# A change to a kernel

A Trainium2 kernel in raw Bass. Each change is traced through the code before it is run; then its result is given, and at the end why.

## The inputs

From the reference program:

~~~python
kernel_name = 'mk_decoder_postln_d1_seqx_r2_c5ebb8'
~~~

The reference program's inputs, by name, type and shape:

~~~text
x: float32 [16, 512, 512]
ctx_1024: float32 [16, 77, 512]
mask_BxSxS2_bk0: bool [16, 512, 77]
L0_attn_W_q: float32 [512, 512]
L0_attn_W_k: float32 [512, 512]
L0_attn_W_v: float32 [512, 512]
L0_attn_W_o: float32 [512, 512]
L0_attn_beta_param: float32 [16]
L0_xattn_Wq: float32 [512, 512]
L0_xattn_bq: float32 [512]
L0_xattn_Wk: float32 [512, 512]
L0_xattn_bk: float32 [512]
L0_xattn_Wv: float32 [512, 512]
L0_xattn_bv: float32 [512]
L0_xattn_Wo: float32 [512, 512]
L0_xattn_bo: float32 [512]
L0_ffn_w_gate: float32 [1536, 512]
L0_ffn_w_up: float32 [1536, 512]
L0_ffn_w_down: float32 [512, 1536]
~~~

## The kernel

This version passes the check below. Parts that the changes do not touch are left out, as marked.

~~~python
from contextlib import ExitStack
import concourse.bass as bass
from concourse import mybir
F32 = mybir.dt.float32
F32R = mybir.dt.float32r
BF16 = mybir.dt.bfloat16
I16 = mybir.dt.int16
U16 = mybir.dt.uint16
U8 = mybir.dt.uint8
I32 = mybir.dt.int32
ALU = mybir.AluOpType
ACT = mybir.ActivationFunctionType
AX = mybir.AxisListType.X
RMAX = bass.bass_isa.ReduceOp.max
P = 128
D = 512
# ... lines 17 to 46 left out
        @block.sync
        def _(sp):
            for n, (src, hi, lo) in enumerate(jobs):
                if n >= 2:
                    sp.wait_ge(lo_done, n - 1)
                sp.dma_start(raw[:, n % 2, :, :], src).then_inc(loaded[n % 2], 16)
                if n == 1:
                    prefetch(sp)
        @block.scalar
        def _(act):
            for n, (src, hi, lo) in enumerate(jobs):
                act.wait_ge(loaded[n % 2], 16 * (n // 2 + 1))
                nc.scalar.activation(hi[:, :, :], raw[:, n % 2, :, :], ACT.Copy).then_inc(hi_done, 1)
        @block.vector
        def _(dve):
            for n, (src, hi, lo) in enumerate(jobs):
                dve.wait_ge(hi_done, n + 1)
                nc.vector.tensor_tensor(lo[:, :, :], raw[:, n % 2, :, :], hi[:, :, :], ALU.subtract).then_inc(lo_done, 1)
def self_phase(nc, ident, identb, x, x_t, x1, w, beta, NB):
    K = D // P
    H = 16
    HW = D // H
    HG = P // HW
    S = P // 2
    MW = HW + 1
    SCALE = HW ** -0.5
    with ExitStack() as ctx:
        def sb(name, shape, dt=F32):
            return ctx.enter_context(nc.sbuf_tensor("a_" + name, shape, dt))
        def ps(name, shape):
            return ctx.enter_context(nc.psum_tensor("a_" + name, shape, F32))
        def sem(name):
            return nc.alloc_semaphore("a_" + name)
        wq, wk, wv, wo = ((sb(f"w{n}_hi", [P, K, D], F32R), sb(f"w{n}_lo", [P, K, D], F32R)) for n in "qkvo")
        x_in = sb("x_in", [P, K, TB])
        x_loaded = sem("x_loaded")
        def fetch_x(sp, c):
            sp.dma_start(x_in[:, :, :], x_t[bass.ds(c, 1), :, :, :].rearrange("b k p t -> p (b k) t")).then_inc(x_loaded, 16)
        split_weights_stage(nc, [(src, hi, lo) for src, (hi, lo) in zip(w, (wq, wk, wv, wo))], "aw", lambda sp: fetch_x(sp, 0))
        xt = [(sb(f"xt_hi{u}", [P, K, TB], F32R), sb(f"xt_lo{u}", [P, K, TB], F32R)) for u in range(2)]
        q_t = [sb(f"q_t{u}", [P, K, TB]) for u in range(2)]
        k_t = [sb(f"k_t{u}", [P, K, TB]) for u in range(2)]
        v_n = [sb(f"v_n{u}", [P, 4, H, MW]) for u in range(2)]
# ... lines 90 to 96 stand in the diff
        gain = sb("gain", [P, 2, H])
        beta_b, ones_v = sb("beta_b", [P, H]), sb("ones_v", [P, H])
        tri = sb("tri", [P, P], BF16)
        causal = sb("causal", [P, S], BF16)
        top, top_t = sb("top", [P, HG, HW]), sb("top_t", [P, K, P])
        lane, minus, ones = sb("lane", [P, K]), sb("minus", [P, K]), sb("ones", [P, S])
        p_t = sb("p_t", [P, 2, HG, K * S])
        a_rec = sb("a_rec", [P, H])
        att = sb("att", [P, 2, D])
        o_hi, o_lo = sb("o_hi", [P, K, P], F32R), sb("o_lo", [P, K, P], F32R)
        y = sb("y", [P, 2, D])
        st, mv, var = sb("st", [P, 2, 6]), sb("mv", [P, 2, 2]), sb("var", [P, 2, 1])
        rstd, half = sb("rstd", [P, 2, 1]), sb("half", [P, 1])
        ring = ps("ring", [P, 2, 512])
        score = ps("score", [P, HG, 512])
        mem = ps("mem", [P, 2, 512])
        names = """beta_loaded pool_consts beta_exp consts_done x_hi_done x_lo_done proj_mm proj_out f_exped f_floored feat_done
                   scored topped top_turned top_moved flipped exped exp_seen masked mixed a_recd a_done a_added
                   sk_turned sk_moved mem_read m_gained m_recd m_done delta_done mem_written m_updated m_reset
                   o_turned o_hi_done o_lo_done y_mm y_done stats aggr var_done powed normed stats_seen update_seen write_seen""".split()
        s = {n: sem(n) for n in names}
        r_loaded = [sem(f"r_loaded{u}") for u in range(2)]
        stored = [sem(f"stored{u}") for u in range(2)]
        N = 4 * NB
        ITEMS = [(kind, f) for f in range(K) for kind in "qk"] + [("v", t) for t in range(4)]
        NI = len(ITEMS)
# ... lines 123 to 128 stand in the diff
                for j, use in enumerate(uses):
                    gone = (first and t == 0 and use in ("o", "y")) or (last and (use not in ("o", "y", "sk") or (use == "sk" and t == 3)))
                    out.append((t, use, (6 * t + j) % 2, gone))
            return out
        def ring_before(t, use, first, last):
            uses = ring_uses(first, last)
            at = next(n for n, u in enumerate(uses) if u[0] == t and u[1] == use)
            bank = uses[at][2]
            for n in range(at - 1, -1, -1):
                if uses[n][2] == bank and not uses[n][3]:
                    return 0, uses[n][0], uses[n][1]
            if first:
                return (0, -1, NI - 1) if bank == 1 else (0, -1, "sk")
            for u in reversed(ring_uses(False, False)):
                if u[2] == bank:
                    return -1, u[0], u[1]
        block = ctx.enter_context(nc.Block())
        def blocks(eng, emit):
            emit(0, 0, True, False, True)
            with eng.Fori(0, (NB - 4) // 2) as i:
                emit(i * 2 + 1, 1, False, False, True)
                emit(i * 2 + 2, 0, False, False, True)
            emit(NB - 3, 1, False, False, True)
            emit(NB - 2, 0, False, False, False)
            emit(NB - 1, 1, False, True, False)
        @block.sync
        def _(sp):
            sp.dma_start(beta_b[:, :], beta).then_inc(s["beta_loaded"], 16)
            def load_x(c):
                sp.wait_ge(s["x_lo_done"], c * 4)
                fetch_x(sp, c)
            def load_residual(n, b, t):
                wait(sp, stored[t % 2], b * 32 + 16 * (t // 2))
                sp.dma_start(y[:, t % 2, :], x[bass.ds(b, 1), :, t, :].rearrange("b p d -> p (b d)")).then_inc(r_loaded[t % 2], 16)
            def store(n, b, t):
                sp.wait_ge(s["normed"], n + 1)
                sp.dma_start(x1[bass.ds(b, 1), :, t, :].rearrange("b p d -> p (b d)"), y[:, t % 2, :]).then_inc(stored[t % 2], 16)
            load_x(1)
            def emit(b, u, first, last, more):
                for t in range(4):
                    if t == 0 and more:
                        load_x(b + 2)
                    if t >= 2:
                        store(b * 4 + t - 2, b, t - 2)
                    elif not first:
                        store(b * 4 + t - 2, b - 1, t + 2)
                    load_residual(b * 4 + t, b, t)
            blocks(sp, emit)
            store(N - 2, NB - 1, 2)
            store(N - 1, NB - 1, 3)
            for u in range(2):
                sp.wait_ge(stored[u], 16 * 2 * NB)
        @block.tensor
        def _(pe):
            def ring_free(b, t, use, first, last):
                back, bt, before = ring_before(t, use, first, last)
                c = b + back
                if before == "sk":
                    pe.wait_ge(s["sk_moved"], c * 4 + bt + 2)
                elif before == "o":
                    pe.wait_ge(s["o_lo_done"], c * 4 + bt)
                elif before == "y":
                    pe.wait_ge(s["y_done"], c * 4 + bt)
                else:
                    pe.wait_ge(s["proj_out"], (c if bt < 0 else c + 1) * NI + before + 1)
            def project(c, u, i, bank):
                kind, f = ITEMS[i]
                if i == 0:
                    pe.wait_ge(s["x_lo_done"], c * 4 + 4)
                out = ring[:, bank, :]
                xt_hi, xt_lo = xt[u]
                cols = slice(f * P, (f + 1) * P)
                for k in range(K):
                    if kind == "v":
                        parts = ((xt_hi[:, k, cols], wv[0][:, k, :]), (xt_lo[:, k, cols], wv[0][:, k, :]), (xt_hi[:, k, cols], wv[1][:, k, :]))
                    else:
                        hi, lo = wq if kind == "q" else wk
                        parts = ((hi[:, k, cols], xt_hi[:, k, :]), (hi[:, k, cols], xt_lo[:, k, :]), (lo[:, k, cols], xt_hi[:, k, :]))
                    for m, (a, r) in enumerate(parts):
                        mm = nc.tensor.matmul(out, a, r, start=(k == 0 and m == 0), stop=(k == K - 1 and m == 2))
                mm.then_inc(s["proj_mm"], 1)
            def read_memory(n, g, c, t):
                if g == 0:
                    pe.wait_ge(s["feat_done"], n * 2 + 2)
                    if t == 0:
                        pe.wait_ge(s["m_reset"], c + 1)
                wait(pe, s["m_updated"], n * 2 + g)
                cols = slice((1 - g) * S, (2 - g) * S)
# ... lines 217 to 224 stand in the diff
                if g == 0:
                    pe.wait_ge(s["sk_moved"], n + 1)
                pe.sem_inc(s["write_seen"], 1)
# ... lines 228 to 236 stand in the diff
                wait(pe, s["a_done"], n)
                for h in range(HG):
                    nc.tensor.matmul(score[:, h, 0:K * S], identb[:, :], causal[:, :].unsqueeze(1).broadcast_to([P, K, S]),
                                     start=True, stop=False, skip_group_check=True)
                for f in range(K):
                    for g in range(2):
                        cols = slice(t * P + (1 - g) * S, t * P + (2 - g) * S)
                        for h in range(HG):
                            rows = slice(h * HW, (h + 1) * HW)
                            mm = nc.tensor.matmul(score[g * S:(g + 1) * S, h, f * S:(f + 1) * S], q_t[u][rows, f, cols], k_t[u][rows, f, cols],
                                                  start=False, stop=(f == K - 1), skip_group_check=True)
                mm.then_inc(s["scored"], 1)
            def turn_top(n):
                pe.wait_ge(s["topped"], n + 1)
                nc.tensor.transpose(score[:, 0, K * S:K * S + P], top[:, :, :].rearrange("p h w -> p (h w)"), ident[:, :]).then_inc(s["top_turned"], 1)
            def flipped_scores(n, u, t):
                pe.wait_ge(s["top_moved"], n + 1)
                for f in range(K):
                    for g in range(2):
                        cols = slice(t * P + (1 - g) * S, t * P + (2 - g) * S)
                        for h in range(HG):
                            rows = slice(h * HW, (h + 1) * HW)
                            nc.tensor.matmul(score[(1 - g) * S:(2 - g) * S, h, (K + f) * S:(K + f + 1) * S], k_t[u][rows, f, cols], q_t[u][rows, f, cols],
                                             start=(f == 0), stop=False, skip_group_check=True)
                for g in range(2):
                    for h in range(HG):
                        rows = slice(h * HW, (h + 1) * HW)
                        mm = nc.tensor.matmul(score[(1 - g) * S:(2 - g) * S, h, K * S:2 * K * S], ones[rows, :],
                                              top_t[rows, :, g * S:(g + 1) * S], start=False, stop=True, skip_group_check=True)
                mm.then_inc(s["flipped"], 1)
            def attend(n, c, u, t):
# ... lines 268 to 274 stand in the diff
                                              start=(head % 8 == 0), stop=(head % 8 == 7), skip_group_check=True)
                mm.then_inc(s["mixed"], 1)
            def turn_sk(n, r, bank):
                pe.wait_ge(s["feat_done"], n * 2 + 2)
                for f in range(K):
                    mm = nc.tensor.transpose(ring[:, bank, f * P:(f + 1) * P], feat[:, r, f, 1, :], ident[:, :])
                mm.then_inc(s["sk_turned"], 1)
            def turn_o(n, r, bank):
                pe.wait_ge(s["a_added"], n * 2 + 2)
                for k in range(K):
                    mm = nc.tensor.transpose(ring[:, bank, k * P:(k + 1) * P], att[:, r, k * P:(k + 1) * P], ident[:, :])
                mm.then_inc(s["o_turned"], 1)
            def project_o(n, bank):
                pe.wait_ge(s["o_lo_done"], n + 1)
                for k in range(K):
                    for m, (o, a) in enumerate(((o_hi, wo[0]), (o_lo, wo[0]), (o_hi, wo[1]))):
                        mm = nc.tensor.matmul(ring[:, bank, :], o[:, k, :], a[:, k, :], start=(k == 0 and m == 0), stop=(k == K - 1 and m == 2))
                mm.then_inc(s["y_mm"], 1)
            for i in range(NI):
                if i >= 2:
                    pe.wait_ge(s["proj_out"], i - 1)
                project(0, 0, i, i % 2)
            pe.wait_ge(s["pool_consts"], CONSTS_POOL)
            pe.wait_ge(s["consts_done"], CONSTS_DVE)
            pe.wait_ge(s["proj_out"], NI - 1)
            turn_sk(0, 0, 0)
            scores(0, 0, 0)
            def emit(b, u, first, last, more):
                for t in range(4):
                    n = b * 4 + t
                    r = t % 2
                    def item(i):
                        if not last:
                            ring_free(b, t, i, first, last)
                            project(b + 1, 1 - u, i, (6 * t + USES[t].index(i)) % 2)
                    read_memory(n, 0, b, t)
                    if not (first and t == 0):
                        ring_free(b, t, "o", first, last)
                        turn_o(n - 1, 1 - r, 6 * t % 2)
                    turn_top(n)
                    item(PER * t)
                    write_memory(n, 0)
                    flipped_scores(n, u, t)
                    if not (first and t == 0):
# ... lines 319 to 336 left out
        def _(act):
# ... lines 338 to 344 left out
            def item_out(c, u, i, bank):
# ... lines 346 to 348 left out
                if kind == "v":
                    ins = nc.scalar.activation(v_n[u][:, f, :, 0:HW], src.rearrange("p (h w) -> p h w", h=H), ACT.Copy)
                else:
                    ins = nc.scalar.activation((q_t if kind == "q" else k_t)[u][:, f, :], src, ACT.Copy)
                ins.then_inc(s["proj_out"], 1)
# ... lines 354 to 359 left out
            def exp(n):
                act.wait_ge(s["flipped"], n + 1)
                wait(act, s["mixed"], n)
                for g in range(2):
                    rows = slice((1 - g) * S, (2 - g) * S)
                    nc.scalar.activation(p_t[rows, g, :, :], score[rows, :, K * S:2 * K * S], ACT.Exp, scale=SCALE).then_inc(s["exped"], 1)
            def sk_out(n, bank):
                act.wait_ge(s["sk_turned"], n + 1)
                wait(act, s["mem_written"], n * 2)
                nc.scalar.activation(sk_n[:, :], ring[:, bank, :], ACT.Copy).then_inc(s["sk_moved"], 1)
# ... lines 370 to 407 left out
        def _(pool):
# ... lines 409 to 414 left out
            nc.gpsimd.memset(delta[:, :, HW:MW], 1.0).then_inc(s["pool_consts"], 1)
            nc.gpsimd.memset(half[:, :], -0.5).then_inc(s["pool_consts"], 1)
            nc.gpsimd.memset(ones[:, :], 1.0).then_inc(s["pool_consts"], 1)
            def reset(b):
                wait(pool, s["m_updated"], b * 8)
                wait(pool, s["a_added"], b * 8)
                pool.sem_inc(s["update_seen"], 1)
                nc.gpsimd.memset(state[:, :, :], 0.0).then_inc(s["m_reset"], 1)
            def mask(n):
                for g in range(2):
                    pool.wait_ge(s["exped"], n * 2 + g + 1)
                    pool.sem_inc(s["exp_seen"], 1)
                    keys = p_t[:, g, :, :].rearrange("p h (f e) -> p (h f) e", e=S)
                    nc.gpsimd.affine_select(out=keys, in_=keys, compare_op=ALU.is_ge, fill=0.0, base=(1 - g) * S,
                                            pattern=[[0, HG * K], [1, S]], channel_multiplier=-1).then_inc(s["masked"], 1)
            def add_memory(n, r):
                for g in range(2):
                    rows = slice(0, S) if g == 0 else slice(S, P)
# ... lines 433 to 438 left out
                    nc.gpsimd.tensor_tensor(att[rows, r, :], att[rows, r, :], m_out[rows, g, :, :].rearrange("p h w -> p (h w)"), ALU.add).then_inc(s["a_added"], 1)
# ... lines 440 to 458 left out
        def _(dve):
# ... lines 460 to 466 left out
            nc.vector.tensor_scalar(beta_b[:, :], beta_b[:, :], 1.0, 1e30, ALU.add, ALU.min).then_inc(s["consts_done"], 1)
            nc.vector.tensor_scalar(ones_v[:, :], ones_v[:, :], 1.0, 1e30, ALU.add, ALU.min).then_inc(s["consts_done"], 1)
            dve.wait_ge(s["consts_done"], 2)
            nc.vector.tensor_copy(gain[0:S, 0, :], beta_b[0:S, :]).then_inc(s["consts_done"], 1)
            nc.vector.tensor_copy(gain[S:P, 1, :], beta_b[S:P, :]).then_inc(s["consts_done"], 1)
            nc.vector.memset(gain[S:P, 0, :], 1.0).then_inc(s["consts_done"], 1)
            nc.vector.memset(gain[0:S, 1, :], 1.0).then_inc(s["consts_done"], 1)
            for tile in v_n:
                nc.vector.tensor_copy(tile[:, :, :, HW], ones_v[:, :].unsqueeze(1).broadcast_to([P, 4, H])).then_inc(s["consts_done"], 1)
            nc.vector.tensor_copy(causal[0:S, :], tri[0:S, 0:S]).then_inc(s["consts_done"], 1)
            nc.vector.tensor_copy(causal[S:P, :], tri[S:P, S:P]).then_inc(s["consts_done"], 1)
            nc.vector.tensor_reduce(lane[:, :], ident[:, :].rearrange("p (h w) -> p w h", h=HG)[:, 0:K, :], AX, ALU.max).then_inc(s["consts_done"], 1)
            dve.wait_ge(s["consts_done"], 11)
            nc.vector.tensor_scalar(minus[:, :], lane[:, :], -1.0, None, ALU.mult).then_inc(s["consts_done"], 1)
            dve.wait_ge(s["consts_done"], CONSTS_DVE)
            def features(n, u, t, r):
                cols = slice(t * P, (t + 1) * P)
                for j, src in enumerate((q_t[u], k_t[u])):
                    dve.wait_ge(s["f_exped"], n * 2 + j + 1)
                    nc.vector.tensor_scalar(f_exp[:, j, :, :], f_exp[:, j, :, :], 1.0, None, ALU.min).then_inc(s["f_floored"], 1)
                for j, src in enumerate((q_t[u], k_t[u])):
                    dve.wait_ge(s["f_floored"], n * 2 + j + 1)
                    nc.vector.scalar_tensor_tensor(feat[:, r, :, j, :], src[:, :, cols], 0.0, f_exp[:, j, :, :], ALU.max, ALU.add).then_inc(s["feat_done"], 1)
            def peaks(n):
                dve.wait_ge(s["scored"], n + 1)
                nc.vector.tensor_reduce(top[:, :, 0:K], score[:, :, 0:K * S].rearrange("p h (f e) -> p h f e", e=S), AX, ALU.max).then_inc(s["topped"], 1)
            mem_h = mem[:, :, 0:8 * MW].rearrange("p b (h w) -> p b h w", w=MW)
            mix_h = score[:, 0:2, 0:8 * MW].rearrange("p b (h w) -> p b h w", w=MW)
            def recall(n, g, u, t):
                i = n * 2 + g
                dve.wait_ge(s["mem_read"], i + 1)
                nc.vector.scalar_tensor_tensor(m_rec[:, g, :].rearrange("p (b h) -> p b h", b=2), mem_h[:, :, :, HW], MEM_EPS,
                                               gain[:, g, :].rearrange("p (b h) -> p b h", b=2), ALU.add, ALU.mult).then_inc(s["m_gained"], 1)
                dve.wait_ge(s["m_gained"], i + 1)
                nc.vector.reciprocal(m_rec[:, g, :], m_rec[:, g, :]).then_inc(s["m_recd"], 1)
                dve.wait_ge(s["m_recd"], i + 1)
                wait(dve, s["a_added"], i - 1)
                nc.vector.tensor_tensor(m_out[:, g, :, :].rearrange("p (b h) w -> p b h w", b=2), mem_h[:, :, :, 0:HW],
                                        m_rec[:, g, :].rearrange("p (b h) -> p b h", b=2).unsqueeze(3).broadcast_to([P, 2, 8, HW]), ALU.mult).then_inc(s["m_done"], 1)
                dve.wait_ge(s["m_done"], i + 1)
                rows = slice(S, P) if g == 0 else slice(0, S)
                nc.vector.tensor_tensor(delta[rows, :, 0:HW], v_n[u][rows, t, :, 0:HW], m_out[rows, g, :, :], ALU.subtract).then_inc(s["delta_done"], 1)
            def spread(n):
                dve.wait_ge(s["top_turned"], n + 1)
                wait(dve, s["flipped"], n)
                nc.vector.tensor_tensor(top_t[:, :, :], score[:, 0, K * S:K * S + P].unsqueeze(1).broadcast_to([P, K, P]),
                                        minus[:, :].unsqueeze(2).broadcast_to([P, K, P]), ALU.mult).then_inc(s["top_moved"], 1)
            def update(n, g):
# ... lines 515 to 521 stand in the diff
                dve.wait_ge(s["mixed"], n + 1)
                nc.vector.reciprocal(a_rec[:, :].rearrange("p (b h) -> p b h", b=2), mix_h[:, :, :, HW]).then_inc(s["a_recd"], 1)
                dve.wait_ge(s["a_recd"], n + 1)
                wait(dve, s["o_turned"], n - 1)
                nc.vector.tensor_tensor(att[:, r, :].rearrange("p (b h w) -> p b h w", b=2, h=8), mix_h[:, :, :, 0:HW],
                                        a_rec[:, :].rearrange("p (b h) -> p b h", b=2).unsqueeze(3).broadcast_to([P, 2, 8, HW]), ALU.mult).then_inc(s["a_done"], 1)
            def o_low(n, bank):
                dve.wait_ge(s["o_hi_done"], n + 1)
                nc.vector.tensor_tensor(o_lo[:, :, :], ring[:, bank, :].rearrange("p (k m) -> p k m", k=K), o_hi[:, :, :], ALU.subtract).then_inc(s["o_lo_done"], 1)
            def add(n, r, bank, residuals):
                dve.wait_ge(s["y_mm"], n + 1)
                dve.wait_ge(r_loaded[r], residuals)
                nc.vector.tensor_tensor(y[:, r, :], ring[:, bank, :], y[:, r, :], ALU.add).then_inc(s["y_done"], 1)
            def moments(n, r):
                dve.wait_ge(s["y_done"], n + 1)
                nc.vector.bn_stats(st[:, r, :], y[:, r, :]).then_inc(s["stats"], 1)
                dve.wait_ge(s["stats"], n + 1)
                dve.sem_inc(s["stats_seen"], 1)
                nc.vector.bn_aggr(mv[:, r, :], st[:, r, :]).then_inc(s["aggr"], 1)
                dve.wait_ge(s["aggr"], n + 1)
                wait(dve, s["powed"], n - 1)
                nc.vector.tensor_scalar(var[:, r, :], mv[:, r, 1:2], LN_EPS, None, ALU.add).then_inc(s["var_done"], 1)
            def norm(n, r):
                dve.wait_ge(s["powed"], n + 1)
                nc.vector.tensor_scalar(y[:, r, :], y[:, r, :], mv[:, r, 0:1], rstd[:, r, :], ALU.subtract, ALU.mult).then_inc(s["normed"], 1)
            features(0, 0, 0, 0)
            for k in range(K):
                x_low(1, 1, k)
            peaks(0)
            def emit(b, u, first, last, more):
                for t in range(4):
                    n = b * 4 + t
                    r = t % 2
                    recall(n, 0, u, t)
                    spread(n)
                    if not (first and t == 0):
                        o_low(n - 1, 0)
                    update(n, 0)
                    if not (first and t < 2):
                        norm(n - 2, r)
                    if not (last and t == 3):
                        features(n + 1, u if t < 3 else 1 - u, (t + 1) % 4, 1 - r)
                    recall(n, 1, u, t)
                    if not (first and t == 0):
                        add(n - 1, 1 - r, 0, b * 32 + 16 * ((t + 1) // 2))
                    attended(n, r)
# ... lines 568 to 577 left out
            add(N - 1, 1, 1, 32 * NB)
            moments(N - 1, 1)
            norm(N - 1, 1)
def cross_phase(nc, ident, identb, x1, x2, ctx_t, mask, w, bq, bk, bv, bo, x_top, NB):
    K = D // P
    XH = 8
    HD = D // XH
    C = CTX
    CP = C + 1
    SCALE = HD ** -0.5
    with ExitStack() as ctx:
        def sb(name, shape, dt=F32):
            return ctx.enter_context(nc.sbuf_tensor("x_" + name, shape, dt))
        def ps(name, shape):
            return ctx.enter_context(nc.psum_tensor("x_" + name, shape, F32))
# ... lines 593 to 635 left out
        names = """consts_loaded pool_consts bias_scaled x_turned xt_hi_done xt_lo_done q_mm q_done c_hi_done c_lo_done
                   k_mm k_moved k_turned k_done v_mm v_done m_done keep_done x_biased scored topped shifted exped summed
                   p_turned p_moved mixed recd kept p_normed o_hi_done o_lo_done y_mm y_done stats aggr
                   var_done powed normed absmaxed stats_seen""".split()
# ... lines 640 to 681 left out
        def _(pe):
            def turn_x(c, k):
# ... lines 684 to 690 left out
                for t in range(4):
                    mm = nc.tensor.transpose(wide[:, k % 2, t * P:(t + 1) * P], x_in[:, t, k * P:(k + 1) * P], ident[:, :])
                mm.then_inc(s["x_turned"], 1)
            def project_q(c, f):
# ... lines 695 to 700 left out
                for k in range(K):
                    for n, (a, x) in enumerate(((wq[0], xt_hi), (wq[0], xt_lo), (wq[1], xt_hi))):
                        mm = nc.tensor.matmul(wide[:, f // 3, :], a[:, k, f * P:(f + 1) * P], x[:, k, :],
                                              start=(k == 0 and n == 0), stop=(k == K - 1 and n == 2))
                mm.then_inc(s["q_mm"], 1)
            def project_c(c, bank, weights, done):
                for k in range(K):
                    for n, (x, a) in enumerate(((c_hi, weights[0]), (c_lo, weights[0]), (c_hi, weights[1]))):
                        mm = nc.tensor.matmul(wide[0:C, bank, :], x[:, k, 0:C], a[:, k, :],
                                              start=(k == 0 and n == 0), stop=(k == K - 1 and n == 2))
                mm.then_inc(done, 1)
# ... lines 712 to 714 left out
            def turn_k(c):
                pe.wait_ge(s["k_moved"], c + 1)
                for f in range(K):
                    mm = nc.tensor.transpose(wide[:, 1, f * C:(f + 1) * C], k_n[:, f * P:(f + 1) * P], ident[0:C, 0:C])
                mm.then_inc(s["k_turned"], 1)
# ... lines 720 to 736 left out
            def scores(n, c, u, t):
# ... lines 738 to 742 left out
                for g in range(2):
                    nc.tensor.matmul(score[:, g, 0:4 * C], identb[:, :],
                                     m_neg[u][:, t, :].unsqueeze(1).broadcast_to([P, 4, C]), start=True, stop=False, skip_group_check=True)
                for f in range(4):
                    for g in range(2):
                        mm = nc.tensor.matmul(score[:, g, f * C:(f + 1) * C], q_t[u][g * HD:(g + 1) * HD, f, t * P:(t + 1) * P],
                                              k_t[u][g * HD:(g + 1) * HD, f, :], start=False, stop=(f == 3), skip_group_check=True)
                mm.then_inc(s["scored"], 1)
            def turn_p(n, r):
                pe.wait_ge(s["p_normed"], n + 1)
                wait(pe, s["p_moved"], n * 2)
                for g in range(2):
                    for f in range(4):
                        mm = nc.tensor.transpose(turn[0:C, g, f * P:(f + 1) * P], probs[:, r, 2 * f + g, :], ident[:, :])
                    mm.then_inc(s["p_turned"], 1)
            def attend(n, r, c, u):
# ... lines 759 to 761 left out
                for f in range(4):
                    for g in range(2):
                        mm = nc.tensor.matmul(mix[g * HD:(g + 1) * HD, 0, f * P:(f + 1) * P], v_n[u][:, 2 * f + g, :], p_t[r][:, 2 * f + g, :],
                                              start=True, stop=True, skip_group_check=True)
                mm.then_inc(s["mixed"], 1)
            def project_o(n):
                pe.wait_ge(s["o_lo_done"], n + 1)
                wait(pe, s["y_done"], n)
                for k in range(K):
                    for m, (o, a) in enumerate(((o_hi, wo[0]), (o_lo, wo[0]), (o_hi, wo[1]))):
                        mm = nc.tensor.matmul(mix[:, 1, :], o[:, k, :], a[:, k, :], start=(k == 0 and m == 0), stop=(k == K - 1 and m == 2))
                mm.then_inc(s["y_mm"], 1)
# ... lines 774 to 799 left out
        def _(act):
# ... lines 801 to 824 left out
            def k_out(c, u):
                act.wait_ge(s["k_turned"], c + 1)
                for f in range(K):
                    ins = nc.scalar.activation(k_t[u][:, f, :], wide[:, 1, f * C:(f + 1) * C], ACT.Identity, bias=bk_c[:, f:f + 1])
                ins.then_inc(s["k_done"], 1)
# ... lines 830 to 866 left out
        def _(pool):
            nc.gpsimd.memset(c_in[:, :, C:CP], 0.0).then_inc(s["pool_consts"], 1)
            nc.gpsimd.memset(half[:, :], -0.5).then_inc(s["pool_consts"], 1)
            def bias_x(b, t):
                pool.wait_ge(r_loaded[t % 2], b * 32 + (t // 2) * 16 + 16)
                nc.gpsimd.tensor_tensor(x_res[:, t % 2, :], x_res[:, t % 2, :], bo_b[:, :], ALU.add).then_inc(s["x_biased"], 1)
# ... lines 873 to 884 left out
        def _(dve):
# ... lines 886 to 891 left out
            def v_out(c, u):
                dve.wait_ge(s["v_mm"], c + 1)
                nc.vector.tensor_tensor(v_n[u][:, :, :], wide[0:C, 0, :].rearrange("c (h d) -> c h d", h=XH),
                                        bv_b[0:C, :].rearrange("c (h d) -> c h d", h=XH), ALU.add).then_inc(s["v_done"], 1)
# ... lines 896 to 908 left out
            def normalise(n, r, c, u, t):
                dve.wait_ge(s["exped"], n + 1)
                nc.vector.tensor_reduce(total[:, r, :], probs[:, r, :, :], AX, ALU.add).then_inc(s["summed"], 1)
# ... lines 912 to 921 left out
            def add(n, r):
                dve.wait_ge(s["y_mm"], n + 1)
                dve.wait_ge(s["x_biased"], n + 1)
                nc.vector.tensor_tensor(y[:, r, :], mix[:, 1, :], x_res[:, r, :], ALU.add).then_inc(s["y_done"], 1)
# ... lines 926 to 932 left out
                nc.vector.tensor_scalar(var[:, r, :], mv[:, r, 1:2], LN_EPS, None, ALU.add).then_inc(s["var_done"], 1)
# ... lines 934 to 949 left out
            def emit(b, u, first, last):
                for t in range(4):
# ... lines 952 to 964 left out
                    if not (first and t == 0):
                        add(n - 1, 1 - r)
# ... lines 967 to 977 left out
            add(N - 1, 1)
            norm(N - 1, 1, 32 * NB - 16)
def gate_stage(nc, ident, x_top, x2, gate, xt_kept, w_gate, w_up, wg_hi, wg_lo, wu_hi, wu_lo, xt_hi, xt_lo, xs, gate_top, gate_max, NBLK):
    K = D // P
# ... lines 982 to 984 left out
    with ExitStack() as ctx:
        def sb(name, shape, dt=F32):
            return ctx.enter_context(nc.sbuf_tensor("ga_" + name, shape, dt))
# ... lines 988 to 996 left out
        acc = ctx.enter_context(nc.psum_tensor("ga_acc", [P, 4, TB], F32))
        turn = ctx.enter_context(nc.psum_tensor("ga_turn", [P, 2, TB], F32))
# ... lines 999 to 1045 left out
        def _(pe):
# ... lines 1047 to 1065 left out
            for b in range(NBLK):
                pe.wait_ge(lo_done, b + 1)
                for j in range(J):
# ... lines 1069 to 1075 left out
                    for k in range(K):
                        for m, (w, x) in enumerate(((wg_hi, xt_hi[b % 2]), (wg_hi, xt_lo[b % 2]), (wg_lo, xt_hi[b % 2]))):
                            mm = nc.tensor.matmul(acc[:, n % 4, :], w[:, k, j * P:(j + 1) * P], x[:, k, :],
                                                  start=(k == 0 and m == 0), stop=(k == K - 1 and m == 2))
                    mm.then_inc(products, 1)
# ... lines 1081 to 1193 left out
def up_stage(nc, gate, xt_kept, up, silu, silu_abs, wu_hi, wu_lo, xt_hi, xt_lo, xs, ms, gate_top, gate_max, silu_top, up_top, NBLK):
    K = D // P
# ... lines 1196 to 1200 left out
    with ExitStack() as ctx:
        def sb(name, shape, dt=F32):
            return ctx.enter_context(nc.sbuf_tensor("up_" + name, shape, dt))
# ... lines 1204 to 1213 left out
        acc = ctx.enter_context(nc.psum_tensor("up_acc", [P, 8, TB], F32))
# ... lines 1215 to 1287 left out
        def _(pe):
            for b in range(NBLK):
                wait(pe, lo_done, b)
                for j in range(J):
# ... lines 1292 to 1294 left out
                    for k in range(K):
                        for m, (w, x) in enumerate(((wu_hi, xt_hi[1 - b % 2]), (wu_hi, xt_lo[1 - b % 2]), (wu_lo, xt_hi[1 - b % 2]))):
                            mm = nc.tensor.matmul(acc[:, n % 8, :], w[:, k, j * P:(j + 1) * P], x[:, k, :],
                                                  start=(k == 0 and m == 0), stop=(k == K - 1 and m == 2))
                    mm.then_inc(products, 1)
# ... lines 1300 to 1367 left out
        def _(dve):
# ... lines 1369 to 1382 left out
            nc.vector.tensor_copy(silu_top[:, :], peak[:, 0:1].broadcast_to([P, silu_top.shape[1]])).then_inc(top_set, 1)
# ... lines 1384 to 1421 left out
def product_top_stage(nc, ident, up, silu, silu_abs, ms, up_top, prod_top, h_in, u_in, w_down, wd_hi, wd_lo, NBLK):
# ... lines 1423 to 1427 left out
    K = D // P
    G = D // QBLOCK
    ORDER = [*range(2, NBLK), 0, 1]
    STEPS = [(r, c) for r in range(w_down.shape[0]) for c in range(w_down.shape[2] // D)]
    W = len(STEPS)
    with ExitStack() as ctx:
        def sb(name, shape, dt=F32):
            return ctx.enter_context(nc.sbuf_tensor("pt_" + name, shape, dt))
# ... lines 1436 to 1553 left out
def down_stage(nc, h_in, u_in, up, silu, x2, out, wd_hi, wd_lo, ms, prod_top, NBLK):
    J = HID // P
    with ExitStack() as ctx:
        def sb(name, shape, dt=F32):
            return ctx.enter_context(nc.sbuf_tensor("dn_" + name, shape, dt))
# ... lines 1559 to 1567 left out
        acc = ctx.enter_context(nc.psum_tensor("dn_acc", [P, 4, D], F32))
# ... lines 1569 to 1571 left out
        s = {n: sem(n) for n in "reduced everywhere ps_done half_set u_rounded rounded hi_done lo_done products added stats stats_seen aggr var_done powed normed".split()}
# ... lines 1573 to 1619 left out
        def _(pe):
            for n in range(N):
                pe.wait_ge(s["lo_done"], n + 1)
                wait(pe, s["added"], n - 3)
                for j in range(J):
                    for m, (o, w) in enumerate(((o_hi, wd_hi), (o_hi, wd_lo), (o_lo, wd_hi))):
                        mm = nc.tensor.matmul(acc[:, n % 4, :], o[:, n % 2, j, :], w[:, j, :],
                                              start=(j == 0 and m == 0), stop=(j == J - 1 and m == 2))
                mm.then_inc(s["products"], 1)
# ... lines 1629 to 1638 left out
        def _(dve):
            def product(n):
                b, cols = n // 4, slice(n % 4 * P, (n % 4 + 1) * P)
# ... lines 1642 to 1647 left out
                nc.vector.scalar_tensor_tensor(p_int[:, n % 2, :, :], h_in[b % 2][:, :, cols], ms[:, 4:5], u_int[:, b % 2, :, cols],
# ... lines 1649 to 1652 left out
            def add(n):
# ... lines 1654 to 1657 left out
                nc.vector.scalar_tensor_tensor(y[:, r, :], acc[:, n % 4, :], ms[:, 5:6], x_in[:, r, :], ALU.mult, ALU.add).then_inc(s["added"], 1)
# ... lines 1659 to 1664 left out
                nc.vector.tensor_scalar(var[:, r, :], mv[:, r, 1:2], LN_EPS, None, ALU.add).then_inc(s["var_done"], 1)
# ... lines 1666 to 1680 left out
            for n in range(N):
# ... lines 1682 to 1686 left out
                if n >= 1:
                    add(n - 1)
            norm(N - 2)
            add(N - 1)
            norm(N - 1)
def ffn_phase(nc, ident, x2, gate, up, silu, silu_abs, xt_kept, out, w_gate, w_up, w_down, x_top, NBLK):
    K = D // P
    J = HID // P
    with ExitStack() as ctx:
        def sb(name, shape, dt=F32):
            return ctx.enter_context(nc.sbuf_tensor("ffn_" + name, shape, dt))
# ... lines 1698 to 1713 left out
def identity_stage(nc, tiles):
    with ExitStack() as ctx:
        zeroed, filled = nc.alloc_semaphore("id_zeroed"), nc.alloc_semaphore("id_filled")
        block = ctx.enter_context(nc.Block())
        @block.gpsimd
        def _(pool):
            for n, tile in enumerate(tiles):
                nc.gpsimd.memset(tile[:, :], 0.0).then_inc(zeroed, 1)
                pool.wait_ge(zeroed, n + 1)
                nc.gpsimd.affine_select(out=tile[:, :], in_=tile[:, :], compare_op=ALU.not_equal, fill=1.0, base=0,
                                        pattern=[[-1, P]], channel_multiplier=1).then_inc(filled, 1)
            pool.wait_ge(filled, len(tiles))
def bass_infini_decoder(nc, x, x_t, ctx_t, mask, aq, ak, av, ao, beta, xq, bq, xk, bk, xv, bv, xo, bo, w_gate, w_up, w_down, out):
    NB = x.shape[0] // TB
    scratch = {name: nc.dram_tensor(name, shape, dt, kind="Internal").ap() for name, shape, dt in
               (("x1", list(x.shape), F32), ("x2", list(x.shape), F32), ("gate", [NB, P, HID // P, TB], F32), ("up", [NB, P, HID // P, TB], F32),
                ("silu", [NB, P, HID // P, TB], I16), ("silu_abs", [NB, P, HID // P, TB], I16), ("x2_t", [NB, P, D // P, TB], I16))}
    def tokens(a):
        return a.rearrange("(b t p) d -> b p t d", t=TB // P, p=P)
    def rows(a):
        return a.rearrange("(k p) n -> p k n", p=P)
    with ExitStack() as ctx:
        ident = ctx.enter_context(nc.sbuf_tensor("ident", [P, P], F32))
        identb = ctx.enter_context(nc.sbuf_tensor("identb", [P, P], BF16))
        x_top = ctx.enter_context(nc.sbuf_tensor("x2_top", [P, NB * TB // P], F32))
        identity_stage(nc, (ident, identb))
        with nc.cleanup_on_exit():
            self_phase(nc, ident, identb, tokens(x), x_t, tokens(scratch["x1"]), [rows(w) for w in (aq, ak, av, ao)],
                       beta.broadcast_to([P, beta.shape[1]]), NB)
        with nc.cleanup_on_exit():
            cross_phase(nc, ident, identb, tokens(scratch["x1"]), tokens(scratch["x2"]), ctx_t, mask, [rows(w) for w in (xq, xk, xv, xo)],
                        bq, bk, bv.broadcast_to([P, D]), bo.broadcast_to([P, D]), x_top, NB)
        with nc.cleanup_on_exit():
            ffn_phase(nc, ident, tokens(scratch["x2"]), scratch["gate"], scratch["up"], scratch["silu"], scratch["silu_abs"], scratch["x2_t"], tokens(out),
                      *(w.rearrange("(r p) c -> r p c", p=P) for w in (w_gate, w_up, w_down)), x_top, NB)
def kernel(**inputs):
    import numpy as _np
    import concourse.bacc as _bacc
    from concourse import mybir as _mybir
    from concourse.bass_utils import run_bass_kernel_spmd as _run
    given = {name: _np.asarray(a) for name, a in inputs.items()}
    x = given["x"]
    B, T, width = x.shape
# ... lines 1757 to 1762 stand in the diff
        "x": x.reshape(B * T, width),
        "x_t": x.reshape(B, T // 128, 2, SEG, width)[:, :, ::-1].reshape(B, T, K, 128).transpose(0, 2, 3, 1),
        "ctx_t": ctx.transpose(0, 2, 1).reshape(B, K, 128, C),
# ... lines 1766 to 1774 stand in the diff
        "bk": columns(given["L0_xattn_bk"]),
        "xv": given["L0_xattn_Wv"],
        "bv": given["L0_xattn_bv"][None],
        "xo": given["L0_xattn_Wo"],
        "bo": given["L0_xattn_bo"][None],
        "w_gate": given["L0_ffn_w_gate"],
        "w_up": given["L0_ffn_w_up"],
        "w_down": given["L0_ffn_w_down"],
    }
    nc = _bacc.Bacc("TRN2", target_bir_lowering=False, num_devices=1)
    arrays, args = {}, []
    for name, a in layouts.items():
        a = _np.ascontiguousarray(a)
        arrays["in_" + name] = a
        args.append(nc.dram_tensor("in_" + name, a.shape, _mybir.dt.from_np(a.dtype), kind="ExternalInput").ap())
    args.append(nc.dram_tensor("out_x", (B * T, width), _mybir.dt.float32, kind="ExternalOutput").ap())
    bass_infini_decoder(nc, *args)
    r = _run(nc, [arrays], core_ids=[0])
    return r.results[0]["out_x"].reshape(B, T, width)
~~~

## The check

Each version is built for the chip and then run in the instruction-level simulator with its race detector on. The run must end, and the outputs must be finite and agree with the reference within bounds. A version can fail by a data race, a semaphore race, a deadlock, NaN or inf, wrong values, a read of memory that it has not written, or a refusal by the build. The simulator fills memory that was never written with NaN and refuses most reads of bytes that still belong to an earlier tile.

## Change 1, to the kernel above

~~~diff
--- before.py
+++ after.py
@@ -90,7 +90,7 @@
         feat = sb("feat", [P, 2, K, 2, P])
         f_exp = sb("f_exp", [P, 2, K, 2 * S])
         sk_n = sb("sk_n", [P, D])
-        state = sb("state", [P, K, HG * MW])
+        state = sb("state", [P, K, 2 * MW])
         m_rec = sb("m_rec", [P, 2, H])
         m_out = sb("m_out", [P, 2, H, HW])
         delta = sb("delta", [P, H, MW])
@@ -123,6 +123,8 @@
         PER = NI // 4
         CONSTS_POOL, CONSTS_DVE = 7, 12
         USES = [("o", 3 * t, "y", 3 * t + 1, 3 * t + 2, "sk") for t in range(4)]
+        def head_at(f, h):
+            return h // 2 * 8 + f * 2 + h % 2
         def ring_uses(first, last):
             out = []
             for t, uses in enumerate(USES):
@@ -217,8 +219,10 @@
                 for f in range(K):
                     for j in range(2):
                         rows = slice((g + j) % 2 * S, ((g + j) % 2 + 1) * S)
-                        mm = nc.tensor.matmul(mem[rows, f // 2, (f % 2) * HG * MW:(f % 2 + 1) * HG * MW], feat[:, t % 2, f, j, cols],
-                                              state[:, f, :], start=(f % 2 == 0), stop=(f % 2 == 1), skip_group_check=True)
+                        for e in range(2):
+                            pair = slice(e * S, (e + 1) * S)
+                            mm = nc.tensor.matmul(mem[rows, e, f * 2 * MW:(f + 1) * 2 * MW], feat[pair, t % 2, f, j, cols],
+                                                  state[pair, f, :], start=(f == 0), stop=(f == K - 1), skip_group_check=True)
                 mm.then_inc(s["mem_read"], 1)
             def write_memory(n, g):
                 pe.wait_ge(s["delta_done"], n * 2 + g + 1)
@@ -228,9 +232,9 @@
                 rows = slice(S, P) if g == 0 else slice(0, S)
                 for f in range(K):
                     for h in range(HG):
-                        head = f * HG + h
-                        mm = nc.tensor.matmul(mem[h * HW:(h + 1) * HW, 0, f * MW:(f + 1) * MW], sk_n[rows, head * HW:(head + 1) * HW],
-                                              delta[rows, head, :], start=(f == 0), stop=(f == K - 1), skip_group_check=True)
+                        place = f * HG + h
+                        mm = nc.tensor.matmul(mem[h * HW:(h + 1) * HW, 0, f * MW:(f + 1) * MW], sk_n[rows, place * HW:(place + 1) * HW],
+                                              delta[rows, head_at(f, h), :], start=(f == 0), stop=(f == K - 1), skip_group_check=True)
                 mm.then_inc(s["mem_written"], 1)
             def scores(n, u, t):
                 pe.wait_ge(s["feat_done"], n * 2 + 2)
@@ -268,7 +272,7 @@
                 pe.wait_ge(s["masked"], n * 2 + 2)
                 pe.wait_ge(s["proj_out"], c * NI + NI)
                 for head in range(H):
-                    f, h = head // HG, head % HG
+                    f, h = head % 8 // 2, head // 8 * 2 + head % 2
                     for g in range(2):
                         mm = nc.tensor.matmul(score[g * S:(g + 1) * S, head // 8, (head % 8) * MW:(head % 8 + 1) * MW],
                                               p_t[:, g, h, f * S:(f + 1) * S], v_n[u][:, t, head, :],
@@ -515,7 +519,7 @@
                 dve.wait_ge(s["mem_written"], n * 2 + g + 1)
                 for h in range(HG):
                     rows = slice(h * HW, (h + 1) * HW)
-                    old = state[rows, :, h * MW:(h + 1) * MW]
+                    old = state[rows, :, h % 2 * MW:(h % 2 + 1) * MW]
                     ins = nc.vector.tensor_tensor(old, mem[rows, 0, 0:K * MW].rearrange("p (f w) -> p f w", f=K), old, ALU.add)
                 ins.then_inc(s["m_updated"], 1)
             def attended(n, r):
@@ -1757,6 +1761,10 @@
     K, SEG = width // 128, 64
     ctx = given["ctx_1024"]
     C = ctx.shape[1]
+    def by_pairs(a, axis):
+        shape = a.shape
+        split = a.reshape(shape[:axis] + (4, 2, 2, -1) + shape[axis + 1:])
+        return _np.moveaxis(split, axis + 1, axis).reshape(shape)
     def columns(bias):
         return bias.reshape(K, 128).T
     layouts = {
@@ -1766,9 +1774,9 @@
         "mask": given["mask_BxSxS2_bk0"].reshape(B, T // 128, 128, C),
         "aq": given["L0_attn_W_q"].T,
         "ak": given["L0_attn_W_k"].T,
-        "av": given["L0_attn_W_v"].T,
-        "ao": given["L0_attn_W_o"].T,
-        "beta": given["L0_attn_beta_param"][None],
+        "av": by_pairs(given["L0_attn_W_v"].T, 1),
+        "ao": by_pairs(given["L0_attn_W_o"].T, 0),
+        "beta": by_pairs(given["L0_attn_beta_param"][None], 1),
         "xq": given["L0_xattn_Wq"],
         "bq": columns(given["L0_xattn_bq"]),
         "xk": given["L0_xattn_Wk"],
~~~

### Trace

1. The hunks in order.
 - `state` shrinks from [P, 4, 132] to [P, 4, 66] in SBUF.
 - `head_at(f, h) = h // 2 * 8 + f * 2 + h % 2` is new.
 - `read_memory`: one 128-row matmul per (f, j) becomes two 64-row matmuls over `pair`. The bank of `mem` becomes `e`, at columns `f * 66`.
 - `write_memory`: `head` is renamed `place` for `sk_n`, and `delta` is indexed by `head_at(f, h)`.
 - `attend`: (f, h) is now derived from `head` by a new formula.
 - `update`: the column block of `state` becomes `h % 2`.
 - The host gains `by_pairs`, applied to `av` axis 1, `ao` axis 0 and `beta` axis 1.

2. The constants are K=4, H=16, HW=32, HG=4, S=64, MW=33. Per partition `state` falls from 4*132*4 = 2112 bytes to 1056, so space is not in question. The only printed uses of `state` are the `reset` memset, `read_memory` and `update`. The memset covers `state[:, :, :]`, so it adapts to the new shape.

3. Question: is the map of heads a bijection, and is `attend` its inverse?
 - head_at(0,0)=0, (0,1)=1, (0,2)=8, (0,3)=9, (1,0)=2, (3,3)=8+6+1=15. All sixteen values occur once.
 - `attend` at head 0 gives f=0, h=0. Head 9 gives f=9%8//2=0, h=2+1=3. Head 10 gives f=1, h=2, and head_at(1,2)=8+2=10. Head 15 gives f=3, h=3.
 The two formulas invert each other. The start flags still follow `head % 8 == 0`, the first matmul in each bank and partition half, so that accounting is unchanged.

4. Question: does the host permutation give the same order?
 - `split` reshapes the 512 columns to (4, 2, 2, 32), indexed (f, h//2, h%2, w). `moveaxis(axis + 1, axis)` gives (h//2, f, h%2, w), so the new head is h//2*8 + f*2 + h%2, which is `head_at`.
 - For `av`, axis 1 of `W_v.T` holds the value outputs. For `ao`, axis 0 holds the inputs of the output projection. For `beta`, (1, 16) splits to (1, 4, 2, 2, 1).
 - `aq` and `ak` stay in place order, and `q_t`, `k_t`, `feat`, `p_t` and `sk_n` are indexed by f and row block h, or by place.
 `_np` is bound at the top of `kernel`, and `ascontiguousarray` follows, so the arrays are well formed.

5. Everything indexed by new head must agree. `v_n[u][:, f, :, 0:HW]` is filled from columns of the permuted `wv`. `gain` and the last column of `v_n` come from `beta_b` and `ones_v`, each [P, H]. The load line for `beta_b` is shown, while the line making `ones_v` is left out. It precedes the printed elementwise +1 step, and both per-head rows keep the order of `beta` if it is elementwise too. `m_out`, `att` and `a_rec` use (b h) with eight heads per bank, and `delta` is indexed by the same heads. `att` is transposed in 128-column blocks and meets `wo` rows in the same order. No array mixes the two orders.

6. `read_memory` by hand, g=0. At f=0, j=0, `rows`=0:64. With e=0 the stationary is `feat[0:64, t % 2, 0, 0, cols]`, 64 by 64. The moving operand is `state[0:64, 0, :]`, 66 columns, and the output is `mem[0:64, 0, 0:66]`. With e=1, rows 64:128 of both operands go to bank 1, same columns. At f=3 the columns are 198:264, within 512.
 Head (f,h) lands in bank h//2 at position f*2+h%2, which is head_at. `mem_h` reads `0:8 * MW`, 264 columns of each bank, all written. Both operands start at the same partition, 0 or 64, and the output at 0 or 64, each allowed by the Trainium skill's TensorE page on tile positions.

7. Question: does the shorter contraction lose or mix heads? Rows 0:32 belong to h=0 and 32:64 to h=1. `update` adds h=0 into columns 0:33 and h=1 into 33:66 of their own rows. The other block of each row remains zero from `reset`. For e=1, h=2 uses rows 64:96, columns 0:33, and h=3 rows 96:128, columns 33:66. The pair matmul is block diagonal, and the terms dropped were zeros before.

8. Question: do the start flags clear a partial result? The Trainium skill's PSUM page says a first matmul clears bits over its bank and quadrants only. For each of the four (rows, bank) pairs the f=0 matmul starts, and f=1,2,3 use fresh columns whose bits are clear, so they overwrite. Rows 0:64 and 64:128 are separate quadrants, and e chooses separate banks. No column is written twice, so the results stand.

9. Question: do different row tiles meet in one bank? The same page warns that unordered TensorE writes from different row tiles of one tiling mode into one bank and quadrant collide. In `read_memory` bank 0 receives only e=0 (rows 0:64) and bank 1 only e=1 (rows 64:128), so the two tiles may overlap harmlessly.
 `write_memory` with g=0 uses rows 64:128 into bank 0. It waits `delta_done` >= 2n+1, which follows `mem_read` through `recall`. The next `read_memory` has `wait(pe, s["m_updated"], n * 2 + g)`, which follows `mem_written`. Those waits separate the tiles.

10. Question: does the last-matmul increment cover both banks? `mm.then_inc(s["mem_read"], 1)` sits on f=3, j=1, e=1. The TensorE page states that matmuls complete in program order even when tiles overlap, so bank 0 is done as well. Bank 1 is rewritten by the next read only after `write_memory` waited on `delta_done`, past the `m_done` read of both banks.

11. `write_memory`: place 5 (f=1, h=1) takes `sk_n` columns 160:192 and `delta` head_at=3, and writes `mem[32:64, 0, 33:66]`. `delta[:, 3, 32]` is 1.0 from the whole-column memset. `update` pairs `mem[rows, 0, 0:132]` viewed [32,4,33] with `state[rows, :, 33:66]`, also [32,4,33] and starting on the same partition. One input is PSUM and one SBUF, legal on VectorE. `m_updated` still rises once per (n, g), after four in-order adds on disjoint rows.

12. `reset` still waits `m_updated` and `a_added`, and t=0 reads wait `m_reset` >= c+1. No semaphore count changed anywhere. The riskiest new access is the pair of row-tiled matmuls into `mem`, closed by `mem[rows, e, ...]` giving each row tile its own bank. The forecast is a pass, with residual doubt in the unprinted lines.

Verdict before the run: it passes the check (chance of passing: 93 in 100).

### Result

The version passed the check. It also gave the right result on a Trainium2 chip.

## Why change 1 passed

A near version failed with a data race:

~~~text
PsumBankConflict: PSUM bank conflict (core 0): PE WRITE(a_mem) and the earlier PE WRITE(a_mem) both use PSUM bank 6, partitions 0-31, and nothing orders them: the earlier instruction is PE instruction #185 and engine PE is only synchronized with PE instructions through #132. PSUM collision: two Tensor Engine matmuls from different row tiles (stationary operands at SBUF partitions 0 and 32, tiling mode 32x64) write the same PSUM bank quadrant (partitions 0-63 and 0-63) without ordering. The PE array runs different row tiles of one tiling mode concurrently; on trn2 this is NRT error 1004 (PSUM_COLLISION) at 4 or more fp32 columns per matmul and silently wrong sums at 1-2 columns.
[cut]
~~~

From that version to this one:

~~~diff
--- before.py
+++ after.py
@@ -91,5 +91,5 @@
         f_exp = sb("f_exp", [P, 2, K, 2 * S])
         sk_n = sb("sk_n", [P, D])
-        state = sb("state", [P, K, MW])
+        state = sb("state", [P, K, 2 * MW])
         m_rec = sb("m_rec", [P, 2, H])
         m_out = sb("m_out", [P, 2, H, HW])
@@ -124,4 +124,6 @@
         CONSTS_POOL, CONSTS_DVE = 7, 12
         USES = [("o", 3 * t, "y", 3 * t + 1, 3 * t + 2, "sk") for t in range(4)]
+        def head_at(f, h):
+            return h // 2 * 8 + f * 2 + h % 2
         def ring_uses(first, last):
             out = []
@@ -218,8 +220,8 @@
                     for j in range(2):
                         rows = slice((g + j) % 2 * S, ((g + j) % 2 + 1) * S)
-                        for h in range(HG):
-                            head, lanes = f * HG + h, slice(h * HW, (h + 1) * HW)
-                            mm = nc.tensor.matmul(mem[rows, head // 8, (head % 8) * MW:(head % 8 + 1) * MW], feat[lanes, t % 2, f, j, cols],
-                                                  state[lanes, f, :], start=(head % 8 == 0), stop=(head % 8 == 7), skip_group_check=True)
+                        for e in range(2):
+                            pair = slice(e * S, (e + 1) * S)
+                            mm = nc.tensor.matmul(mem[rows, e, f * 2 * MW:(f + 1) * 2 * MW], feat[pair, t % 2, f, j, cols],
+                                                  state[pair, f, :], start=(f == 0), stop=(f == K - 1), skip_group_check=True)
                 mm.then_inc(s["mem_read"], 1)
             def write_memory(n, g):
@@ -231,7 +233,7 @@
                 for f in range(K):
                     for h in range(HG):
-                        head = f * HG + h
-                        mm = nc.tensor.matmul(mem[h * HW:(h + 1) * HW, 0, f * MW:(f + 1) * MW], sk_n[rows, head * HW:(head + 1) * HW],
-                                              delta[rows, head, :], start=(f == 0), stop=(f == K - 1), skip_group_check=True)
+                        place = f * HG + h
+                        mm = nc.tensor.matmul(mem[h * HW:(h + 1) * HW, 0, f * MW:(f + 1) * MW], sk_n[rows, place * HW:(place + 1) * HW],
+                                              delta[rows, head_at(f, h), :], start=(f == 0), stop=(f == K - 1), skip_group_check=True)
                 mm.then_inc(s["mem_written"], 1)
             def scores(n, u, t):
@@ -271,5 +273,5 @@
                 pe.wait_ge(s["proj_out"], c * NI + NI)
                 for head in range(H):
-                    f, h = head // HG, head % HG
+                    f, h = head % 8 // 2, head // 8 * 2 + head % 2
                     for g in range(2):
                         mm = nc.tensor.matmul(score[g * S:(g + 1) * S, head // 8, (head % 8) * MW:(head % 8 + 1) * MW],
@@ -516,5 +518,9 @@
             def update(n, g):
                 dve.wait_ge(s["mem_written"], n * 2 + g + 1)
-                nc.vector.tensor_tensor(state[:, :, :], mem[:, 0, 0:K * MW].rearrange("p (f w) -> p f w", f=K), state[:, :, :], ALU.add).then_inc(s["m_updated"], 1)
+                for h in range(HG):
+                    rows = slice(h * HW, (h + 1) * HW)
+                    old = state[rows, :, h % 2 * MW:(h % 2 + 1) * MW]
+                    ins = nc.vector.tensor_tensor(old, mem[rows, 0, 0:K * MW].rearrange("p (f w) -> p f w", f=K), old, ALU.add)
+                ins.then_inc(s["m_updated"], 1)
             def attended(n, r):
                 dve.wait_ge(s["mixed"], n + 1)
@@ -1756,4 +1762,8 @@
     ctx = given["ctx_1024"]
     C = ctx.shape[1]
+    def by_pairs(a, axis):
+        shape = a.shape
+        split = a.reshape(shape[:axis] + (4, 2, 2, -1) + shape[axis + 1:])
+        return _np.moveaxis(split, axis + 1, axis).reshape(shape)
     def columns(bias):
         return bias.reshape(K, 128).T
@@ -1765,7 +1775,7 @@
         "aq": given["L0_attn_W_q"].T,
         "ak": given["L0_attn_W_k"].T,
-        "av": given["L0_attn_W_v"].T,
-        "ao": given["L0_attn_W_o"].T,
-        "beta": given["L0_attn_beta_param"][None],
+        "av": by_pairs(given["L0_attn_W_v"].T, 1),
+        "ao": by_pairs(given["L0_attn_W_o"].T, 0),
+        "beta": by_pairs(given["L0_attn_beta_param"][None], 1),
         "xq": given["L0_xattn_Wq"],
         "bq": columns(given["L0_xattn_bq"]),
~~~

The place most easily broken is `read_memory`, where shorter stationary operands become separate row tiles of the PE array. The PSUM page states that different row tiles of one tiling mode may not write one bank and quadrant at the same time, and that software must order them. In this version `for e in range(2)` picks both the rows (`pair`, 0:64 or 64:128) and the bank (`mem[rows, e, ...]`), so each row tile keeps a bank to itself.

The near version looped `for h in range(HG)` over `lanes` of 32 rows and wrote `mem[rows, head // 8, ...]`. With head = f * HG + h, all four h of one f share a bank: at f=0, heads 0 to 3 go to bank index 0 from SBUF partitions 0, 32, 64 and 96. The message reports exactly that kind of pair: stationary operands at partitions 0 and 32, tiling mode 32x64, outputs both on partitions 0-63, PSUM bank 6. The pair is likely h=0 and h=1 of one f.

Putting heads 0-1 of each f in bank 0 and 2-3 in bank 1 changes the head order, so `head_at`, `attend` and `by_pairs` must agree; they do. Widening `state` to `2 * MW` lets one 64-row matmul serve two heads, because `update` fills only each head's own block and `reset` leaves the other zero.

The trace in hindsight. The forecast was right. Step 9 decided it: rows 0:64 meet only bank 0 and rows 64:128 only bank 1 in `read_memory`, and the waits on `delta_done` and `m_updated` part those matmuls from `write_memory`, whose own row tile alternates with g. Steps 3 and 4 recount correctly: head_at(1,2)=10, and the host axes give h//2*8 + f*2 + h%2. Step 5 rested on the left-out line making `ones_v`; the pass is consistent with its order agreeing, as wrong gains or normalisers should have shown in the values, within the check's bounds.

To carry over. When a matmul is split along its contraction rows into row tiles, check that tiles of one tiling mode with different stationary start partitions write different PSUM banks or quadrants, or are ordered by a wait or an explicit drain, and that any head reordering made for this is matched in every array indexed by head.
